# A change to a kernel

A Trainium2 kernel in raw Bass. Each change is traced through the code before it is run; then its result is given, and at the end why.

## The inputs

From the reference program:

~~~python
kernel_name = 'mk_audio_tower_d1_tok_aud1d768_r4_1e7425'
~~~

The reference program's inputs, by name, type and shape:

~~~text
x: float32 [32, 40000]
L0_tok_mel_filters: float32 [40, 51]
L0_tok_dct: float32 [13, 40]
L0_tok_w_proj: float32 [13, 192]
L0_tok_b_proj: float32 [192]
L0_attn_norm1_w: float32 [192]
L0_attn_norm2_w: float32 [192]
L0_attn_wq: float32 [192, 512]
L0_attn_wk: float32 [192, 512]
L0_attn_wv: float32 [192, 192]
L0_attn_wo: float32 [192, 192]
L0_attn_bo: float32 [192]
L0_attn_u_param: float32 [8, 64]
L0_attn_v_param: float32 [8, 64]
L0_attn_w_pos: float32 [8, 64, 32]
L0_attn_w1: float32 [192, 384]
L0_attn_b1: float32 [384]
L0_attn_w2: float32 [384, 192]
L0_attn_b2: float32 [192]
L0_ffn_gate_weight: float32 [16, 192]
L0_ffn_Wg: float32 [16, 768, 192]
L0_ffn_Wu: float32 [16, 768, 192]
L0_ffn_Wd: float32 [16, 192, 768]
L0_ffn_Ws_g: float32 [384, 192]
L0_ffn_Ws_u: float32 [384, 192]
L0_ffn_Ws_d: float32 [192, 384]
~~~

## The kernel

This version passes the check below. Parts that the changes do not touch are left out, as marked.

~~~python
import math
from contextlib import ExitStack
import numpy as np
import concourse.bass as bass
from concourse import mybir
F32 = mybir.dt.float32
F32R = mybir.dt.float32r
ALU = mybir.AluOpType
ACT = mybir.ActivationFunctionType
AX_X = mybir.AxisListType.X
BATCH, AUDIO = 32, 40000
FRAME_LEN, FRAME_STEP = 100, 160
FRAMES = 1 + (AUDIO - FRAME_LEN) // FRAME_STEP
BINS = FRAME_LEN // 2 + 1
MELS, MFCC, D = 40, 13, 192
# ... lines 16 to 18 left out
DFF = 2 * D
# ... lines 20 to 32 left out
NDE = ND + 1
# ... lines 34 to 38 left out
SCALE = 1.0 / math.sqrt(DK)
# ... lines 40 to 69 left out
def tower(nc, w, sh, hx_d, bias_d, h1_d, xs_d, xnT_d, scT_d, sem, n_batch=BATCH):
# ... lines 71 to 75 left out
    with ctx:
# ... lines 77 to 88 left out
        n1w = sb("n1w", [128, 2])
        n2w = sb("n2w", [128, 2])
        b1 = sb("b1", [128, DFF // 128])
# ... lines 92 to 111 left out
        hsp = sb("hsp", [128, 2, 2, FRAMES], F32R)
# ... lines 113 to 137 left out
        gT = sb("gT", [128, DFF // 128, FRAMES])
# ... lines 139 to 151 left out
        tps = pb("tps", [128, 512])
# ... lines 153 to 161 left out
        t_hi = sem("t_hi")
        c_hi = sem("c_hi")
        fr_ld = sem("fr_ld")
        t_mm = sem("t_mm")
        t_ev = sem("t_ev")
        t_ch = sem("t_ch")
        hx_st = sem("hx_st")
        q_mm = sem("q_mm")
# ... lines 170 to 185 left out
        c_mm = sem("c_mm")
        c_ev = sem("c_ev")
# ... lines 188 to 197 left out
        T_USES, C_USES, D_USES, Q_USES = 4, 5, 3, 16
        T_CHAIN, C_CHAIN, D_CHAIN = 13, 6, 8
        QK_SLOT = {0: 0, 2: 1, 4: 2, 6: 3}
        QK_USE = [0, 4, 9, 13]
# ... lines 202 to 204 left out
        R_USE = [2, 3, 7, 8, 11, 12, 14, 15]
# ... lines 206 to 210 left out
        def q_freed(eng, b, use):
            wait(eng, q_ev[use % 2], 2 * (Q_USES // 2 * b + use // 2))
        def q_count(b, use):
            return 2 * (Q_USES // 2 * b + use // 2 + 1)
        def q_evacuated(eng, b, use):
            wait(eng, q_ev[use % 2], q_count(b, use))
        def folded(i, k):
            return (tps, cps)[i][:, k * 128:(k + 1) * 128].rearrange("q (p n) -> q p n", n=N_POS)
# ... lines 219 to 232 left out
        def bank2(ps, n, rows):
            return ps[0:rows, 0:2 * n].rearrange("p (t n) -> p t n", t=2)
        block = ctx.enter_context(nc.Block())
        @block.sync
        def _(sp):
# ... lines 238 to 248 left out
            loads = [
# ... lines 250 to 255 left out
                (n1w[:], w["n1w"]), (n2w[:], w["n2w"]), (b1[:], w["b1"]),
# ... lines 257 to 278 left out
            def body(bt, bq, bb_, bc, bd):
                if bb_ is None and bc is not None:
                    load_shared()
                for s in range(SLOTS):
                    if bt is not None and s == 0:
                        if not isinstance(bt, int) or bt > 0:
                            sp.wait_ge(t_mm, T_USES * bt - 3)
                            load_frames(bt)
                    if bb_ is not None and s + 2 < HEADS:
                        load_bias(bb_, s + 2)
                    br, pair = biases(s, bq, bb_)
# ... lines 290 to 303 left out
                    if bb_ is not None and s == 5:
                        apart(sp, READY, (hx_st, 32 * (bb_ + 1)), (c_xb, bb_))
                        sprayed(sp, hxl[:], hx_d[bass.ds(bb_ * FRAMES, FRAMES), :].rearrange("(t p) n -> p t n", p=TP), hxl_ld)
# ... lines 307 to 322 left out
        def _(pool):
# ... lines 324 to 332 left out
            pool.wait_ge(z_set, 7)
            def vz_copy(b, i):
                apart(pool, READY, (q_ev[0], q_count(b, V_USE[0])), (q_ev[1], q_count(b, V_USE[1])),
                      (pv_mm, HEADS * (b - 1) + 4 * i + 4))
                g.tensor_copy(vz[:, :, QUAD * i:QUAD * i + QUAD, 0:DV], vtmp[:, :, i * KD:(i + 1) * KD].rearrange("p t (h n) -> p t h n", h=4)).then_inc(vz_in, 1)
            def body(bt, bq, bb_, bc, bd):
                for s in range(SLOTS):
                    if bc is not None and s == 0:
                        apart(pool, READY, (r_inv, bc + 1), (inv_mm, bc))
                        g.tensor_copy(rinv_w[:].rearrange("p t h n -> p (t h) n"),
                                      rinv[:].rearrange("p t (h n) -> p (t h) n", n=1).to_broadcast([TP, NT * HEADS, VC])).then_inc(r_wide, 1)
                    if bd is not None and s == 0:
                        apart(pool, READY, (d_ch, D_CHAIN * bd + D_CHAIN))
                        g.tensor_copy(xs[:, :, D:256], xs[:, :, 128:D]).then_inc(x_dup, 1)
                    if bb_ is not None and s == 1:
                        vz_copy(bb_, 1)
                    if bc is not None and s == 1:
                        pool.wait_ge(hxl_ld, 32 * (bc + 1))
                        g.tensor_tensor(hxl[:], hxl[:], bb[:], ALU.add).then_inc(c_hb, 1)
                    if bc is not None and s == 3:
                        pool.wait_ge(c_ch, C_CHAIN * bc + 3)
                        g.tensor_tensor(c_y[:], c_v[:], power[:, 0:NT], ALU.pow).then_inc(c_ch, 1)
                    if bc is not None and s == 4:
                        apart(pool, READY, (c_ch, C_CHAIN * bc + C_CHAIN))
                        g.tensor_tensor(xb[:], x1[:], hxl[:, :, 0:D], ALU.add).then_inc(c_xb, 1)
                    if bc is not None and s == 7:
                        pool.wait_ge(d_ch, D_CHAIN * bc + 5)
                        g.tensor_tensor(d_y[:], d_v[:], power[:, 0:NT], ALU.pow).then_inc(d_ch, 1)
                    if bd is not None and s == 4:
                        pool.wait_ge(d_ev, D_USES * bd + 3)
                        g.dma_start(scT_d[:, bass.ds(bd * FRAMES, FRAMES)], scT[:]).then_inc(scT_st, 16)
                    if bt is not None and s == 5:
                        pool.wait_ge(t_ch, T_CHAIN * bt + 8)
                        g.tensor_tensor(t_y[:], t_v[:], power[:], ALU.pow).then_inc(t_ch, 1)
                    if bq is not None and s == 5:
                        vz_copy(bq, 0)
            rounds(pool, body)
            pool.wait_ge(scT_st, 16 * n_batch)
        @block.scalar
        def _(act):
            a = nc.scalar
            a.preload_act_table_set(EXP_SET)
            act.wait_ge(w_ld, W_LOADS)
            act.wait_ge(z_set, 7)
            for k in range(2):
                a.activation(wsp[:, 2 * k, 0:ALL_COLS], wraw[:, k], ACT.Copy).then_inc(w_hi, 1)
            act.wait_ge(fold_mm, 1)
            for k in range(2):
                for i in range(2):
                    a.activation(pos_cols(slice(0, 128), 2 * k, i), folded(i, k), ACT.Copy).then_inc(w_hi, 1)
            def shared_high():
                act.wait_ge(sh.ld, 16 * 8)
                for i in range(2):
                    a.activation(sh.wsp[:, i, 0], sh.wraw[:, i, 0], ACT.Copy).then_inc(sh.w_hi, 1)
                    a.activation(sh.wsp[:, i, 2], sh.wraw[:, i, 1], ACT.Copy).then_inc(sh.w_hi, 1)
                act.wait_ge(sh.x_ld[0], 48)
                for k in range(2):
                    a.activation(sh.xsp[:, 0, 0, k], sh.xraw[:, 0, k], ACT.Copy).then_inc(sh.x_hi, 1)
            def body(bt, bq, bb_, bc, bd):
                if bc is None and bd is not None:
                    shared_high()
                for s in range(SLOTS):
                    if bt is not None and s == 4 or bc is not None and s == 6:
                        tables_stale = True
                    else:
                        tables_stale = False
                    if bq is not None and s - 1 in QK_SLOT:
                        p = QK_SLOT[s - 1]
                        act.wait_ge(q_mm, Q_USES * bq + QK_USE[p] + 1)
                        ps = bank2(qps[QK_USE[p] % 2], FRAMES, 128)
                        wait(act, s_mm, HEADS * (bq - 1) + 2 * p + 2)
                        a.activation(qu[:, p], ps[:, 0], ACT.Identity, bias=ucol[:, p:p + 1]).then_inc(q_ev[QK_USE[p] % 2], 1)
                        a.activation(kk[:, p], ps[:, 1], ACT.Copy).then_inc(q_ev[QK_USE[p] % 2], 1)
                    if bc is not None and s == 1:
                        act.wait_ge(inv_mm, bc + 1)
                        wait(act, ot_ev, bc)
                        a.activation(inv_b[:], tps[:, 0:NK * FRAMES].rearrange("p (k n) -> p k n", k=NK), ACT.Copy).then_inc(inv_ev, 1)
                    br, pair = biases(s, bq, bb_)
                    if br is not None:
                        for h in (2 * pair, 2 * pair + 1):
# ... lines 413 to 423 stand in the diff
                            act.wait_ge(s_add, 2 * n + t + 1)
                            if t == 0:
                                wait(act, pt_mm, n - 1)
                                if s == 0:
# ... lines 428 to 433 stand in the diff
                    if bc is not None and s == 3:
                        b0 = C_CHAIN * bc
                        act.wait_ge(c_ev, C_USES * bc + 1)
                        a.activation(junk[:], x1[:, 0], ACT.Square, accum_out=ss[:, 0:1]).then_inc(c_ch, 1)
                        act.wait_ge(c_ch, b0 + 1)
                        a.activation(junk[:], x1[:, 1], ACT.Square, accum_out=ss[:, 1:2]).then_inc(c_ch, 1)
                    if bt is not None and s == 3:
                        act.wait_ge(t_mm, T_USES * bt + 2)
                        a.activation(logmel[0:MELS], tps[0:MELS, 0:FRAMES], ACT.Ln, bias=tiny[:, 0:1]).then_inc(t_ev, 1)
                    if bc is not None and s == 4:
                        act.wait_ge(c_mm, C_USES * bc + 2)
                        ps = bank2(cps, FRAMES, 128)
                        for k in range(2):
                            a.activation(h2sp[:, 0, k], ps[:, k], ACT.Copy, scale=n2w[:, k:k + 1]).then_inc(c_hi, 1)
                    if bt is not None and s == 4:
                        act.wait_ge(t_mm, T_USES * bt + 3)
                        wait(act, hx_st, 32 * bt)
                        a.activation(hx[:, :, 0:D], bank2(tps, D, TP), ACT.Copy).then_inc(t_ev, 1)
                    if bc is not None and s == 5:
                        act.wait_ge(c_mm, C_USES * bc + 3)
# ... lines 454 to 468 stand in the diff
            v = nc.vector
            dve.wait_ge(w_ld, W_LOADS)
            dve.wait_ge(z_set, 7)
            v.tensor_copy(bz[:], braw[:]).then_inc(ini, 1)
            for k, half in ((0, slice(0, 128)), (1, slice(64, 128))):
                dve.wait_ge(w_hi, k + 1)
                v.tensor_tensor(wsp[half, 1 + k, 0:ALL_COLS], wraw[half, k], wsp[half, 2 * k, 0:ALL_COLS].bitcast(F32), ALU.subtract).then_inc(ini, 1)
            dve.wait_ge(fold_mm, 1)
            v.tensor_copy(cq[:], qps[0][:, 0:PAIRS]).then_inc(ini, 1)
            v.tensor_copy(wmel[0:MELS], qps[1][0:MELS, 0:D]).then_inc(ini, 1)
            dve.wait_ge(w_hi, 6)
            for k, half in ((0, slice(0, 128)), (1, slice(64, 128))):
                for i in range(2):
                    v.tensor_tensor(pos_cols(half, 1 + k, i), folded(i, k)[half], pos_cols(half, 2 * k, i).bitcast(F32), ALU.subtract).then_inc(ini, 1)
            def pt_copy(b, h):
                if b is not None:
                    n = HEADS * b + h
                    dve.wait_ge(pt_mm, n + 1)
                    wait(dve, pv_mm, HEADS * b + h - h % QUAD)
                    v.tensor_copy(ptsb[:, h % QUAD], ptps[:]).then_inc(pt_ev, 1)
            def shared_low():
                for i in range(2):
                    for k, half in ((0, slice(0, 128)), (1, slice(64, 128))):
                        dve.wait_ge(sh.w_hi, 2 * i + k + 1)
                        v.tensor_tensor(sh.wsp[half, i, 1 + k], sh.wraw[half, i, k], sh.wsp[half, i, 2 * k].bitcast(F32), ALU.subtract).then_inc(sh.w_lo, 1)
                for k in range(2):
                    dve.wait_ge(sh.x_hi, k + 1)
                    v.tensor_tensor(sh.xsp[:, 0, 1, k], sh.xraw[:, 0, k], sh.xsp[:, 0, 0, k].bitcast(F32), ALU.subtract).then_inc(sh.x_lo, 1)
            def body(bt, bq, bb_, bc, bd):
                if bc is None and bd is not None:
                    shared_low()
                for s in range(SLOTS):
                    if bb_ is not None:
                        n = HEADS * bb_ + s
                        apart(dve, READY, (s_mm, n + 1), (bsk_ld[s % 4], 32 * (2 * bb_ + s // 4 + 1)),
                              (p_exp, 2 * (n - 1)))
                        for t in range(NT):
                            v.tensor_tensor_reduce(out=ssb[:, s % 2, t], in0=sps[s % 2][:, t], in1=bsk[:, s % 4, t],
                                                   scale=-SCALE, scalar=3.0e38, op0=ALU.add, op1=ALU.min,
                                                   accum_out=mx[:, s % 2, t:t + 1]).then_inc(s_add, 1)
                    if bc is not None and s == 0:
                        dve.wait_ge(p_exp, 2 * HEADS * (bc + 1))
                        wait(dve, r_wide, bc)
                        v.reciprocal(rinv[:].rearrange("p t h -> p (t h)"), rs[:].rearrange("p t h -> p (t h)")).then_inc(r_inv, 1)
                    if bc is not None and s == 3:
                        dve.wait_ge(c_mm, C_USES * bc + 1)
                        dve.wait_ge(c_hb, bc + 1)
                        v.tensor_tensor(x1[:], bank2(cps, D, TP), hxl[:, :, D:2 * D], ALU.add).then_inc(c_ev, 1)
                    if bd is not None and s == 1:
                        dve.wait_ge(d_mm, D_USES * bd + 1)
                        wait(dve, c_st, 80 * bd)
                        v.tensor_copy(xnT[:], bank2(cps, FRAMES, KD)).then_inc(d_ev, 1)
                    if bq is not None and s in QW_SLOT:
                        use = QW_USE[QW_SLOT[s]]
                        done = 4 * bq + 2 * QW_SLOT[s]
                        halves = slice(0, 64), slice(64, 128)
                        dve.wait_ge(q_mm, Q_USES * bq + use + 1)
                        for i in range(2):
                            p = 2 * QW_SLOT[s] + i
                            v.tensor_scalar(qw[halves[i], i], qps[use % 2][halves[i], 0:FRAMES], cq[halves[i], p:p + 1], None, ALU.add).then_inc(qw_hi, 1)
                        for i in range(2):
                            p = 2 * QW_SLOT[s] + i
                            dve.wait_ge(qw_hi, done + i + 1)
                            v.scalar_tensor_tensor(out=qw[halves[1 - i], i], in0=qps[use % 2][halves[i], 0:FRAMES], scalar=cq[halves[i], p:p + 1],
                                                   in1=qw[halves[i], i].bitcast(F32), op0=ALU.add, op1=ALU.subtract).then_inc(q_ev[use % 2], 1)
                    if bc is not None and s == 7:
                        dve.wait_ge(c_mm, C_USES * bc + 5)
                        dve.wait_ge(c_xb, bc + 1)
                        wait(dve, c_st, 80 * bc)
                        v.tensor_tensor(h1[:], bank2(cps, D, TP), xb[:], ALU.add).then_inc(c_ev, 1)
                    if s == 0:
# ... lines 540 to 545 stand in the diff
                        for t in range(NT):
                            v.bn_stats(c_stats[:, t], h1[:, t]).then_inc(d_ch, 1)
                        apart(dve, READY, (d_ch, b0 + 2))
                        for t in range(NT):
                            v.bn_aggr(c_mv[:, t], c_stats[:, t]).then_inc(d_ch, 1)
                        dve.wait_ge(d_ch, b0 + 4)
                        v.tensor_scalar(d_v[:], c_mv[:, :, 1], EPS, None, ALU.add).then_inc(d_ch, 1)
                    if bd is not None and s == 0:
                        b0 = D_CHAIN * bd
                        dve.wait_ge(d_ch, b0 + 6)
                        for t in range(NT):
                            v.tensor_scalar(xs[:, t, 0:D], h1[:, t], c_mv[:, t, 0:1], d_y[:, t:t + 1], ALU.subtract, ALU.mult).then_inc(d_ch, 1)
                    if bq is not None and s == 3:
                        for t in range(NT):
                            dve.wait_ge(q_mm, Q_USES * bq + V_USE[t] + 1)
                            if t == 0:
                                wait(dve, vz_in, 2 * bq)
                            v.tensor_copy(vtmp[:, t], qps[V_USE[t] % 2][0:TP, 0:D]).then_inc(q_ev[V_USE[t] % 2], 2)
                    if bc is not None and s == 1:
                        dve.wait_ge(pv_mm, HEADS * (bc + 1))
                        wait(dve, c_mm, C_USES * (bc - 1) + 1)
                        dve.wait_ge(inv_ev, bc + 1)
                        v.tensor_tensor(otsb[:], otps[:], inv_b[:], ALU.mult).then_inc(ot_ev, 1)
                    if bd is not None and s == 2:
                        dve.wait_ge(d_ev, D_USES * bd + 2)
                        v.tensor_scalar(sige[:], sige[:], 1.0, None, ALU.add).then_inc(c_sg, 1)
                        dve.wait_ge(c_sg, 2 * bd + 1)
                        v.reciprocal(xs[:, :, 256:SROW], sige[:]).then_inc(c_sg, 1)
                    if bc is not None and s == 3:
                        dve.wait_ge(c_ch, C_CHAIN * bc + 2)
                        v.tensor_scalar(c_v[:], ss[:], 1.0 / D, EPS, ALU.mult, ALU.add).then_inc(c_ch, 1)
                    if bd is not None and s == 3:
                        dve.wait_ge(d_mm, D_USES * bd + 3)
                        wait(dve, scT_st, 16 * bd)
                        v.tensor_copy(scT[:], cps[0:EXPERTS, 0:FRAMES]).then_inc(d_ev, 1)
                    if bc is not None and s == 3:
                        dve.wait_ge(c_ch, C_CHAIN * bc + 4)
                        for t in range(NT):
                            v.tensor_scalar(h2n[:, t, 0:D], x1[:, t], c_y[:, t:t + 1], None, ALU.mult)
                            v.tensor_scalar(h2n[:, t, D:256], x1[:, t, 128:D], c_y[:, t:t + 1], None, ALU.mult).then_inc(c_ch, 1)
                    if bc is not None and s == 4:
                        ps = bank2(cps, FRAMES, 128)
                        dve.wait_ge(c_hi, 2 * (bc + 1))
                        for k in range(2):
                            ins = v.scalar_tensor_tensor(out=h2sp[:, 1, k], in0=ps[:, k], scalar=n2w[:, k:k + 1], in1=h2sp[:, 0, k].bitcast(F32),
                                                         op0=ALU.mult, op1=ALU.subtract)
                        ins.then_inc(c_ev, 1)
                    if bt is not None and s == 5:
                        b0 = T_CHAIN * bt
                        dve.wait_ge(t_ev, T_USES * bt + 3)
                        for t in range(NT):
                            v.bn_stats(t_stats[:, t], hx[:, t, 0:D]).then_inc(t_ch, 1)
                        apart(dve, READY, (t_ch, b0 + 2))
                        for t in range(NT):
                            v.bn_aggr(t_mv[:, t], t_stats[:, t]).then_inc(t_ch, 1)
                        dve.wait_ge(t_ch, b0 + 4)
                        v.tensor_scalar(t_v[:, 0:NT], t_mv[:, :, 1], EPS, None, ALU.add).then_inc(t_ch, 1)
                        dve.wait_ge(t_ch, b0 + 5)
                        v.reciprocal(t_inv[:], t_v[:, 0:NT]).then_inc(t_ch, 1)
                        dve.wait_ge(t_ch, b0 + 6)
                        v.tensor_tensor(t_inv[:], t_inv[:], t_mv[:, :, 1], ALU.mult).then_inc(t_ch, 1)
                        dve.wait_ge(t_ch, b0 + 7)
                        v.tensor_scalar(t_v[:, NT:2 * NT], t_inv[:], EPS, None, ALU.add).then_inc(t_ch, 1)
                    if bt is not None and s == 6:
                        b0 = T_CHAIN * bt
                        wait(dve, hx_st, 32 * bt)
                        dve.wait_ge(t_ch, b0 + 9)
                        for t in range(NT):
                            v.tensor_scalar(hx[:, t, D:2 * D], hx[:, t, 0:D], t_mv[:, t, 0:1], t_y[:, t:t + 1], ALU.subtract, ALU.mult).then_inc(t_ch, 1)
                    if bt is not None and s == 6:
                        b0 = T_CHAIN * bt
                        for t in range(NT):
# ... lines 618 to 630 stand in the diff
            m = nc.tensor.matmul
            pe.wait_ge(w_ld, W_LOADS)
            for p in range(PAIRS):
                for k in range(2):
                    for i in range(2):
                        rows = slice(64 * i, 64 * i + 64)
                        m(folded(i, k)[:, p], wqT[rows, p, k * 128:(k + 1) * 128], wpz[rows, p, 0, i], start=True, stop=True)
            m(qps[1][0:MELS, 0:D], dct[:], wproj[:], start=True, stop=True)
            for p in range(PAIRS):
                ins = m(qps[0][:, p:p + 1], wpz[:, p].rearrange("d r i n -> d (r i n)"), vcol[:, p:p + 1], start=True, stop=True)
            ins.then_inc(fold_mm, 1)
            pe.wait_ge(ini, 9)
            pe.wait_ge(z_set, 7)
            def transposes(ps, src, s):
                rows = ps.shape[0]
                for k in range(NK):
                    for t in range(NT):
                        ins = nc.tensor.transpose(ps[:, k, t * TP:(t + 1) * TP], src[:, t, k * rows:(k + 1) * rows], ident[0:TP, 0:TP])
                ins.then_inc(s, 1)
            def natural(ps, lhsT, rhs, s):
                nk = rhs.shape[1]
                for t in range(NT):
                    for k in range(nk):
                        ins = m(ps[:, t], lhsT[:, k, t * TP:(t + 1) * TP], rhs[:, k], start=k == 0, stop=k == nk - 1)
                ins.then_inc(s, 1)
            def pair_scores(b, p):
                q_evacuated(pe, b, QK_USE[p])
                wait(pe, s_add, 2 * (HEADS * b + 2 * p))
                for t in range(NT):
                    for i in range(2):
                        rows = slice(64 * i, 64 * i + 64)
                        ins = m(sps[i][:, t], qu[rows, p, t * TP:(t + 1) * TP], kk[rows, p], start=True, stop=True)
                        if t == NT - 1:
                            ins.then_inc(s_mm, 1)
            def probs_T(b, h):
                if b is not None:
                    n = HEADS * b + h
                    pe.wait_ge(p_exp, 2 * n + 2)
                    wait(pe, pt_ev, n)
                    for j in range(NT):
                        for t in range(NT):
                            ins = nc.tensor.transpose(ptps[:, j, t * TP:(t + 1) * TP], prob[:, h % 2, t, j * TP:(j + 1) * TP], ident[0:TP, 0:TP])
                    ins.then_inc(pt_mm, 1)
            def row_inverses(bq, b):
                if b is not None:
                    pe.wait_ge(r_wide, b + 1)
                    if bq is not None:
                        pe.wait_ge(t_ev, T_USES * (bq + 1))
                    wait(pe, inv_ev, b)
                    for k in range(NK):
                        for t in range(NT):
                            each = rinv_w[:, t, QUAD * k:QUAD * k + QUAD].rearrange("p h n -> p (h n)")
                            ins = nc.tensor.transpose(tps[:, k * FRAMES + t * TP:k * FRAMES + (t + 1) * TP], each, ident[0:TP, 0:TP])
                    ins.then_inc(inv_mm, 1)
            def quad_values(b, k):
                if b is not None:
                    pe.wait_ge(vz_in, 2 * b + 1 + k)
                    if k == 0:
                        wait(pe, ot_ev, b)
                    pe.wait_ge(pt_ev, HEADS * b + QUAD * (k + 1))
                    for j in range(NT):
                        for i in range(QUAD):
                            ins = m(otps[VC * i:VC * i + VC, k], vz[:, j, QUAD * k + i], ptsb[:, i, j], start=j == 0, stop=j == NT - 1)
                            if j == NT - 1:
                                ins.then_inc(pv_mm, 1)
            def qk(b, p):
                q_freed(pe, b, QK_USE[p])
                if p == 0:
                    pe.wait_ge(t_ev, T_USES * (b + 1))
                ps = bank2(qps[QK_USE[p] % 2], FRAMES, 128)
                for i in range(2):
                    col = i * HEADS * DK + p * 128
                    for k, (wk, xp, xk) in enumerate(PARTS):
                        ins = m(ps[:, i], wsp[:, wk, col:col + 128], hsp[:, xp, xk], start=k == 0, stop=k == len(PARTS) - 1)
                ins.then_inc(q_mm, 1)
            def body(bt, bq, bb_, bc, bd):
                for s in range(SLOTS):
                    if bq is not None and s in QW_SLOT:
                        use = QW_USE[QW_SLOT[s]]
                        q_freed(pe, bq, use)
                        col = ALL_COLS + 128 * QW_SLOT[s]
                        for k, (wk, xp, xk) in enumerate(PARTS):
                            ins = m(qps[use % 2][:, 0:FRAMES], wsp[:, wk, col:col + 128], hsp[:, xp, xk], start=k == 0, stop=k == len(PARTS) - 1)
                        ins.then_inc(q_mm, 1)
                    if bb_ is not None and s % 2 == 0:
                        pair_scores(bb_, s // 2)
                    br, pair = biases(s, bq, bb_)
                    if br is not None:
                        for h in (2 * pair, 2 * pair + 1):
# ... lines 720 to 722 left out
                            ps = bank2(qps[R_USE[h] % 2], NDE, TP)
                            for t in range(NT):
                                ins = m(ps[:, t], qw[:, pair % 2, t * TP:(t + 1) * TP], bz[:, h % 2], start=True, stop=True)
                            ins.then_inc(q_mm, 1)
                    if s == 0:
                        probs_T(bc, HEADS - 1)
                    if s > 0:
                        probs_T(bb_, s - 1)
# ... lines 731 to 734 left out
                    if bd is not None and s == 0:
                        pe.wait_ge(d_ch, D_CHAIN * bd + D_CHAIN)
                        pe.wait_ge(c_ev, C_USES * bd + 5)
                        transposes(bank2(cps, FRAMES, KD), xs[:, :, 0:D], d_mm)
                    if s == 0:
                        row_inverses(bq, bc)
                    if bt is not None and s == 1:
                        wait(pe, t_ev, T_USES * bt)
# ... lines 743 to 745 left out
                        m(tps[0:2 * BINS, 0:FRAMES], dft[:], frames[:], start=True, stop=True).then_inc(t_mm, 1)
# ... lines 747 to 749 left out
                    if bt is not None and s == 2:
                        pe.wait_ge(t_ev, T_USES * bt + 1)
                        m(tps[0:MELS, 0:FRAMES], mel[:], sq[:], start=True, stop=True).then_inc(t_mm, 1)
                    if bq is not None and s == 2:
                        qk(bq, 1)
                    if bc is not None and s == 2:
# ... lines 756 to 758 left out
                        natural(bank2(cps, D, TP), otsb, wo, c_mm)
                    if bq is not None and s == 3:
                        for t in range(NT):
                            q_freed(pe, bq, V_USE[t])
                            for k, (wk, xp, xk) in enumerate(PARTS):
                                ins = m(qps[V_USE[t] % 2][0:TP, 0:D], hsp[:, xp, xk, t * TP:(t + 1) * TP], wsp[:, wk, slice(*COLS["wv"])], start=k == 0, stop=k == len(PARTS) - 1)
                            ins.then_inc(q_mm, 1)
                    if bd is not None and s == 3:
                        pe.wait_ge(c_sg, 2 * bd + 2)
                        if bc is not None:
                            pe.wait_ge(c_ev, C_USES * bc + 1)
# ... lines 770 to 772 left out
                    if bt is not None and s == 4:
                        pe.wait_ge(t_ev, T_USES * bt + 2)
                        ps = bank2(tps, D, TP)
                        for t in range(NT):
                            ins = m(ps[:, t], logmel[:, t * TP:(t + 1) * TP], wmel[:], start=True, stop=True)
                        ins.then_inc(t_mm, 1)
                    if bc is not None and s == 4:
# ... lines 780 to 782 left out
                        pe.wait_ge(c_ev, C_USES * bc + 1)
                        transposes(bank2(cps, FRAMES, 128), h2n, c_mm)
                    if bq is not None and s == 4:
                        qk(bq, 2)
                    if s == 4:
                        quad_values(bb_, 0)
                    if bc is not None and s == 5:
                        pe.wait_ge(c_ev, C_USES * bc + 2)
                        ps = bank2(cps, FRAMES, 128)
                        for j in range(DFF // 128):
                            col = COLS["w1"][0] + j * 128
                            if j == 2 and bt is not None:
                                pe.wait_ge(t_ev, T_USES * bt + 3)
                            for k, (wk, xp, xk) in enumerate(PARTS):
                                ins = m(ps[:, j] if j < 2 else tps[:, 0:FRAMES], wsp[:, wk, col:col + 128], h2sp[:, xp, xk], start=k == 0, stop=k == len(PARTS) - 1)
                            if j > 0:
                                ins.then_inc(c_mm, 1)
                    if bq is not None and s == 6:
                        qk(bq, 3)
                    if bc is not None and s == 6:
                        pe.wait_ge(c_ev, C_USES * bc + 4)
                        natural(bank2(cps, D, TP), gT, w2, c_mm)
                    if bt is not None and s == 7:
                        pe.wait_ge(t_ch, T_CHAIN * bt + T_CHAIN)
                        pe.wait_ge(t_ev, T_USES * bt + 3)
                        transposes(bank2(tps, FRAMES, 128), h1n, t_mm)
# ... lines 809 to 845 left out
def feed_forward(nc, w, sh, h1_d, xnT_d, scT_d, xs_d, idx_d, out_d, sem, n_exp=EXPERTS):
# ... lines 847 to 855 left out
    HALF = CAPACITY // 2
    HT = HALF // TP
    with ctx:
        ident = sb("ident", [128, 128])
        before = sb("before", [128, 128])
# ... lines 861 to 901 left out
        tps = tp[:, 0:HALF].rearrange("p (t n) -> p t n", n=TP)
# ... lines 903 to 920 left out
        t_hi = sem("e_t_hi")
# ... lines 922 to 929 left out
        t_mm = sem("e_t_mm")
        t_ev = sem("e_t_ev")
# ... lines 932 to 995 left out
                    for dst, src in ((before[:], w["before"]), (ident[:], w["ident"]), (iota[:], w["iota"]), (row[:], w["row"]), (tile[:], w["tile"])):
# ... lines 997 to 1017 left out
        def _(pool):
            g = nc.gpsimd
            last = pool.to_reg(TOKENS - 1)
            def gather(e):
                apart(pool, (c_ld, 80), (ig_ld, 16 * (e + 1)), (t_mm, TR * e), (sc_ev, e))
# ... lines 1023 to 1038 left out
        def _(act):
            a = nc.scalar
            def high(c, par):
                act.wait_ge(x_ld[par], 24 * (c - par) + 48)
                wait(act, s_h_ev, MS * (c - 1))
                for k in range(2):
                    a.activation(s_xsp[:, par, 0, k], s_xraw[:, par, k], ACT.Copy).then_inc(x_hi, 1)
            def weights_high(e):
                act.wait_ge(wgu_ld, 96 * (e + 1))
                wait(act, gu_mm, 2 * UNITS * e)
                for i in range(2):
                    a.activation(wsp[:, i, 0], wraw[:, i, 0], ACT.Copy).then_inc(w_hi, 1)
                    a.activation(wsp[:, i, 2], wraw[:, i, 1], ACT.Copy).then_inc(w_hi, 1)
            def rows_high(e, j):
                act.wait_ge(t_mm, TR * e + j + 1)
                k, half = j % 2, j // 2
                a.activation(xsp[:, 0, k, half * HALF:(half + 1) * HALF], tps.rearrange("p t n -> p (t n)"), ACT.Copy).then_inc(t_hi, 1)
# ... lines 1056 to 1083 left out
        def _(dve):
# ... lines 1085 to 1101 left out
            def gated(c, par, m):
# ... lines 1103 to 1106 left out
                v.tensor_tensor(s_hT[:, m], sg[:, (MS * par + m) % 2], ups[(MS * par + m) % 2][:], ALU.mult).then_inc(s_h_ev, 1)
            def low(c, par):
                for k in range(2):
                    dve.wait_ge(x_hi, 2 * c + k + 1)
                    v.tensor_tensor(s_xsp[:, par, 1, k], s_xraw[:, par, k], s_xsp[:, par, 0, k].bitcast(F32), ALU.subtract).then_inc(x_lo, 1)
# ... lines 1112 to 1117 left out
            def one_hots(e, step):
# ... lines 1119 to 1127 left out
                if step == 2:
                    dve.wait_ge(hot, HOT * e + 2)
                    v.tensor_scalar(val[:, :, 0], flat, row[:, 0:1], None, ALU.mult).then_inc(hot, 1)
                if step == 3:
                    v.tensor_tensor(val[:, :, 1], flat, tile[:].rearrange("p (a n) -> p a n", n=1).to_broadcast([TP, BLOCKS * SPLIT, LO]), ALU.mult).then_inc(hot, 1)
            def list_out(e):
# ... lines 1134 to 1143 left out
                v.scalar_tensor_tensor(out=lsti[:], in0=both[:, LO:2 * LO], scalar=float(TP), in1=both[:, 0:LO], op0=ALU.mult, op1=ALU.add).then_inc(l_ev, 1)
            def rows_in(e, j):
                dve.wait_ge(t_mm, TR * e + j + 1)
                k, half = j % 2, j // 2
                dve.wait_ge(t_hi, TR * e + j + 1)
                part = slice(half * HALF, (half + 1) * HALF)
                v.tensor_tensor(xsp[:, 1, k, part], tps.rearrange("p t n -> p (t n)"), xsp[:, 0, k, part].bitcast(F32), ALU.subtract).then_inc(t_ev, 1)
            def weights_low(e, j):
# ... lines 1152 to 1154 left out
                v.tensor_tensor(wsp[half, i, 1 + k], wraw[half, i, k], wsp[half, i, 2 * k].bitcast(F32), ALU.subtract).then_inc(w_lo, 1)
# ... lines 1156 to 1159 left out
            def route(c, place):
                t = thr[:].bitcast(F32)
                half = BLOCKS // 2
                if c == SEARCH:
# ... lines 1164 to 1168 left out
                    if place == 2:
                        dve.wait_ge(r_mm, 1)
                        v.tensor_scalar(need[:], kps, -1.0, float(CAPACITY), ALU.mult, ALU.add).then_inc(r_ch, 1)
# ... lines 1172 to 1174 left out
                if c == SEARCH + 1:
                    if place == 0:
                        dve.wait_ge(r_mm, 2)
                        v.tensor_tensor(need[:], need[:], kps, ALU.subtract).then_inc(r_ch, 1)
                        dve.wait_ge(r_ch, 5)
                        v.scalar_tensor_tensor(out=eq, in0=run, scalar=need[:], in1=eq, op0=ALU.is_le, op1=ALU.mult).then_inc(r_ch, 1)
# ... lines 1181 to 1186 left out
                if c == SEARCH + 2:
                    if place == 0:
# ... lines 1189 to 1191 left out
                        v.scalar_tensor_tensor(out=run, in0=run, scalar=off[:], in1=hit, op0=ALU.add, op1=ALU.mult).then_inc(r_ch, 1)
# ... lines 1193 to 1257 left out
            def body(e, more, lists):
                for n in range(UNITS):
# ... lines 1260 to 1263 left out
                    v.tensor_tensor(hT[:, m, half * HALF:(half + 1) * HALF], sg[:, n % 2], ups[n % 2][:], ALU.mult).then_inc(h_ev, 1)
                    if lists and n >= UNITS - 2 * HOT and n % 2 == 0:
                        one_hots(e + 2, (n - UNITS + 2 * HOT) // 2)
                for j in range(DN):
# ... lines 1268 to 1274 left out
                    for i in range(2):
                        t = 2 * j + i
                        ins = v.tensor_scalar(y[:, t], dps[j % 2][:, i], gsc[:, t:t + 1], None, ALU.mult)
# ... lines 1278 to 1285 left out
        def _(pe):
# ... lines 1287 to 1300 left out
            def rows_T(e, j):
# ... lines 1302 to 1304 left out
                wait(pe, t_ev, TR * e + j)
                for t in range(HT):
                    ins = nc.tensor.transpose(tps[:, t], xg[:, half * HT + t, k * 128:(k + 1) * 128], ident[0:TP, 0:TP])
                ins.then_inc(t_mm, 1)
# ... lines 1309 to 1334 left out
            def chunk(c, par):
                pe.wait_ge(x_lo, 2 * (c + 1))
                search = not isinstance(c, int) or c < SEARCH
                for m in range(MS):
                    n = MS * c + m
                    b = (MS * par + m) % 2
                    for i, (ps, s) in enumerate(((gps[b], s_g_ev), (ups[b], s_h_ev))):
                        wait(pe, s, n - 1)
                        for k, (wk, xp, xk) in enumerate(PARTS):
                            ins = m_(ps[:], s_wsp[:, i, wk, m * 128:(m + 1) * 128], s_xsp[:, par, xp, xk], start=k == 0, stop=k == 4)
# ... lines 1345 to 1367 left out
            def body(e, more, lists):
                pe.wait_ge(w_lo, WSP * (e + 1))
                pe.wait_ge(t_ev, TR * (e + 1))
                for n in range(UNITS):
                    m, half = n % ME, n // ME
                    for i, (ps, s) in enumerate(((gps, g_ev), (ups, h_ev))):
                        wait(pe, s, UNITS * e + n - 1)
                        for k, (wk, xp, xk) in enumerate(PARTS):
                            ins = m_(ps[n % 2][:], wsp[:, i, wk, m * 128:(m + 1) * 128], xsp[:, xp, xk, half * HALF:(half + 1) * HALF], start=k == 0, stop=k == 4)
# ... lines 1377 to 1417 left out
def layout(i):
    a, f, t = "L0_attn_", "L0_ffn_", "L0_tok_"
    framed = i["x"][:, :FRAMES * FRAME_STEP].reshape(BATCH, FRAMES, FRAME_STEP)[:, :, :FRAME_LEN]
    return {
# ... lines 1422 to 1427 left out
        "n1w": np.stack([i[a + "norm1_w"][:128], np.tile(i[a + "norm1_w"][128:], 2)], 1), "n2w": np.stack([i[a + "norm2_w"][:128], np.tile(i[a + "norm2_w"][128:], 2)], 1),
        "b1": i[a + "b1"].reshape(DFF // 128, 128).T,
# ... lines 1430 to 1446 left out
~~~

## The check

Each version is built for the chip and then run in the instruction-level simulator with its race detector on. The run must end, and the outputs must be finite and agree with the reference within bounds. A version can fail by a data race, a semaphore race, a deadlock, NaN or inf, wrong values, a read of memory that it has not written, or a refusal by the build. The simulator fills memory that was never written with NaN and refuses most reads of bytes that still belong to an earlier tile.

## Change 1, to the kernel above

~~~diff
--- before.py
+++ after.py
@@ -413,11 +413,23 @@
                             act.wait_ge(q_mm, Q_USES * br + R_USE[h] + 1)
                             wait(act, r_st[h % 2], 32 * (4 * br + h // 2))
                             a.activation(rsb[:, h % 2], bank2(qps[R_USE[h] % 2], NDE, TP)[:, :, 0:ND], ACT.Copy).then_inc(q_ev[R_USE[h] % 2], 2)
+                    if bc is not None and s == 6:
+                        act.wait_ge(c_mm, C_USES * bc + 4)
+                        a.activation(gT[:, 2], tps[:, 0:FRAMES], ACT.Gelu, bias=b1[:, 2:3]).then_inc(c_ev, 1)
                     if tables_stale:
                         a.preload_act_table_set(EXP_SET)
                     if bd is not None and s == 2:
                         act.wait_ge(d_mm, D_USES * bd + 2)
                         a.activation(sige[:], cps[0:TP, 0:NT * EXPERTS].rearrange("p (t n) -> p t n", t=NT), ACT.Exp, scale=-1.0).then_inc(d_ev, 1)
+                    def model_high():
+                        act.wait_ge(t_mm, T_USES * bt + 4)
+                        if bq is not None:
+                            act.wait_ge(q_mm, Q_USES * bq + QK_USE[-1] + 1)
+                        ps = bank2(tps, FRAMES, 128)
+                        for k in range(2):
+                            a.activation(hsp[:, 0, k], ps[:, k], ACT.Copy, scale=n1w[:, k:k + 1]).then_inc(t_hi, 1)
+                    if bb_ is None and bt is not None and s == 7:
+                        model_high()
                     if bb_ is not None:
                         n = HEADS * bb_ + s
                         for t in range(NT):
@@ -428,6 +440,8 @@
                                     wait(act, r_inv, bb_)
                             a.activation(prob[:, s % 2, t], ssb[:, s % 2, t], ACT.Exp, bias=mx[:, s % 2, t:t + 1],
                                          scale=-1.0, accum_out=rs[:, t, s:s + 1]).then_inc(p_exp, 1)
+                            if t == 0 and bt is not None and s == 7:
+                                model_high()
                     if bt is not None and s == 1:
                         act.wait_ge(t_mm, T_USES * bt + 1)
                         a.activation(sq[:], tps[0:2 * BINS, 0:FRAMES], ACT.Square).then_inc(t_ev, 1)
@@ -454,15 +468,6 @@
                         ps = bank2(cps, FRAMES, 128)
                         a.activation(gT[:, 0], ps[:, 0], ACT.Gelu, bias=b1[:, 0:1])
                         a.activation(gT[:, 1], ps[:, 1], ACT.Gelu, bias=b1[:, 1:2]).then_inc(c_ev, 1)
-                        act.wait_ge(c_mm, C_USES * bc + 4)
-                        a.activation(gT[:, 2], tps[:, 0:FRAMES], ACT.Gelu, bias=b1[:, 2:3]).then_inc(c_ev, 1)
-                    if bt is not None and s == 7:
-                        act.wait_ge(t_mm, T_USES * bt + 4)
-                        if bq is not None:
-                            act.wait_ge(q_mm, Q_USES * bq + QK_USE[-1] + 1)
-                        ps = bank2(tps, FRAMES, 128)
-                        for k in range(2):
-                            a.activation(hsp[:, 0, k], ps[:, k], ACT.Copy, scale=n1w[:, k:k + 1]).then_inc(t_hi, 1)
             rounds(act, body)
         @block.vector
         def _(dve):
@@ -540,6 +545,13 @@
                         pt_copy(bc, HEADS - 1)
                     if s > 0:
                         pt_copy(bb_, s - 1)
+                    if bt is not None and s == 7:
+                        ps = bank2(tps, FRAMES, 128)
+                        dve.wait_ge(t_hi, 2 * (bt + 1))
+                        for k in range(2):
+                            ins = v.scalar_tensor_tensor(out=hsp[:, 1, k], in0=ps[:, k], scalar=n1w[:, k:k + 1], in1=hsp[:, 0, k].bitcast(F32),
+                                                         op0=ALU.mult, op1=ALU.subtract)
+                        ins.then_inc(t_ev, 1)
                     if bc is not None and s == 7:
                         b0 = D_CHAIN * bc
                         dve.wait_ge(c_ev, C_USES * bc + 5)
@@ -618,13 +630,6 @@
                             dve.wait_ge(t_ch, b0 + 10 + t)
                             v.tensor_scalar(h1n[:, t, 0:D], hx[:, t, D:2 * D], t_y[:, NT + t:NT + t + 1], None, ALU.mult)
                             v.tensor_scalar(h1n[:, t, D:256], hx[:, t, D + 128:2 * D], t_y[:, NT + t:NT + t + 1], None, ALU.mult).then_inc(t_ch, 1)
-                    if bt is not None and s == 7:
-                        ps = bank2(tps, FRAMES, 128)
-                        dve.wait_ge(t_hi, 2 * (bt + 1))
-                        for k in range(2):
-                            ins = v.scalar_tensor_tensor(out=hsp[:, 1, k], in0=ps[:, k], scalar=n1w[:, k:k + 1], in1=hsp[:, 0, k].bitcast(F32),
-                                                         op0=ALU.mult, op1=ALU.subtract)
-                        ins.then_inc(t_ev, 1)
             rounds(dve, body)
         @block.tensor
         def _(pe):
~~~

### Trace

1. Hunks in order.
 - ACT, slot 6: the `gT[:, 2]` Gelu arrives (wait `c_mm` +4, read of `tps`, increment of `c_ev`), placed after the rsb copies and before `if tables_stale`.
 - ACT: `model_high()` is defined (waits on `t_mm` +4 and `q_mm`; reads `tps`, writes `hsp[:, 0, k]`, increments `t_hi`). It is called directly when `bb_ is None`.
 - ACT: it is otherwise called after exp t=0 of slot 7.
 - ACT: both old copies are removed.
 - DVE: the `hsp[:, 1, k]` block with its `t_hi` wait and `t_ev` increment moves before the `d_ch` chain of slot 7.
 - DVE: the old copy at the end of slot 7 is removed.

2. Counts of `c_ev` per round (C_USES = 5): x1 is 1, h2sp low 2, Gelu 1 is 3, Gelu 2 is 4, h1 is 5. Could the later Gelu let 5 overtake 4? PE executes `pe.wait_ge(c_ev, C_USES * bc + 4)` before the `natural` that raises `c_mm` to +5, and DVE's h1 waits for that. For bc = 0 the values are 4, then 5; for bc = 10 they are 54, then 55. The order is fixed.

3. Is `tps` overwritten before the delayed Gelu 2 reads it? PE writes it at slot 5 (j == 2). Its next printed write is the slot 7 transposes, or in a round without bt the next `row_inverses`. Both follow PE's slot 6 wait for `c_ev` +4, which only Gelu 2's completion can satisfy. That also keeps PE and ACT out of this bank together. Natural's write to `cps` sits behind the same wait, so Gelu 0 and 1 have finished reading, ACT being a strict FIFO.

4. Can ACT fail to reach Gelu 2? Ahead of it in slot 6 stand only rsb copies, waiting on `q_mm` and `r_st`. PE issues the slot 6 bias matmuls before `natural`, and its `qk(bq, 3)` needs evacuations (`q_ev`) from earlier uses, which ACT does before Gelu 2. PE's `probs_T(bb_, 5)` needs slot 5 exps, already issued. PE's j = 2 matmul needs h2sp and `t_ev` +3, both from slot 4. No cycle appears in the printed lines; lines 720 to 722 are left out.

5. Activation tables: slot 5 ends with Gelu 0 and 1, slot 6 has Copy, Gelu 2, then `a.preload_act_table_set(EXP_SET)` and the exps. The Trainium skill's ScalarE page says copy appears in every set, so the intervening copies disturb nothing, and the preload still follows the last Gelu. In slot 7 `model_high` between two exps is also Copy.

6. Call coverage: `bb_ is None` and the call inside `if bb_ is not None` are exclusive, and `t == 0` fires once. Each bt gives two `t_hi` increments: 2 after bt = 0, 20 after bt = 9, matching `2 * (bt + 1)`. The closure is called in its own iteration, so bt and bq are current.

7. Does ACT's wait for `t_mm` +4 before exp t=1 close a cycle? PE's slot 7 work ahead of the transposes is `probs_T(bb_, 6)`, needing `p_exp` 2(8b+6)+2 = 16b+14, the slot 6 exps. Slot 7's second exp raises it to 16b+16, first needed by `probs_T(bc, 7)` in the next slot 0. The transposes need `t_ch` 13: slot 5 gives 8, the Pool power 9, DVE slot 6 gives 10 to 13. All precede slot 7.

8. Does DVE's earlier `t_hi` wait block something ACT needs? Exp t=0 needs `s_add` 2n+1, raised at the start of DVE slot 7, where both t are issued. `pt_copy(bb_, 6)` and h1 also precede the wait. What follows it is the `d_ch` chain; its printed consumers are Pool's slot 7 power, DVE and Pool in slot 0, and PE's slot 0 transposes. None stands before PE's slot 7 transposes. The sync lines for stores are left out and decide nothing here.

9. Hazards on `hsp`: PE's last reader in round bq is `qk(bq, 3)`, use 13, and ACT retains `q_mm` +14. DVE's low half follows `t_hi`, so ACT and DVE do not read `tps` together, and the RAW on `hsp[:, 0, k]` is covered. The next PE write to `tps` in `row_inverses` waits for `t_ev` 4(bq+1), the moved DVE increment; `qk` waits for the same value.

10. Moved ahead of the d chain, the DVE block shares no buffer with it: the chain keeps its own `c_ev` +5 wait and uses h1, c_stats, c_mv and d_v. `t_ev` goes 1 to 3 on ACT, 4 on DVE, and the next round's dft waits for `T_USES * bt`. Operands are unchanged, so legality is too.

11. No fault emerges. The riskiest access is Gelu 2's later read of `tps`, closed by PE's `c_ev` +4 wait; the riskiest wait is `t_mm` +4 between the exps, closed by `probs_T` for head 7 coming only in the next slot 0. The forecast is a pass.

Verdict before the run: it passes the check (chance of passing: 93 in 100).

### Result

The version passed the check. It also gave the right result on a Trainium2 chip.

## Why change 1 passed

A near version failed with a data race:

~~~text
PsumBankConflict: PSUM bank conflict (core 0): DVE READ(ps_tps) and the earlier Activation READ(ps_tps) both use PSUM bank 6, partitions 0-31, and nothing orders them: the earlier instruction is Activation instruction #11 and engine DVE is only synchronized with Activation instructions through #10.
Prior Instruction I-1057 : ACT Activation out=[dt.float32r@sb_hsp_set+250:[[1000, 128], [1, 250]]] in=[dt.float32@ps_tps_set+250:[[512, 128], [1, 250]], 0, dt.float32@sb_n1w_set+1:[[2, 128], [1, 1]], 0] func=ActivationFunctionType.Copy  update:S[t_hi]++1
[cut]
~~~

From that version to this one (the hunks that bear on the fault; 3 others are left out):

~~~diff
--- before.py
+++ after.py
@@ -544,6 +548,6 @@
                     if bt is not None and s == 7:
                         ps = bank2(tps, FRAMES, 128)
+                        dve.wait_ge(t_hi, 2 * (bt + 1))
                         for k in range(2):
-                            dve.wait_ge(t_hi, 2 * bt + k + 1)
                             ins = v.scalar_tensor_tensor(out=hsp[:, 1, k], in0=ps[:, k], scalar=n1w[:, k:k + 1], in1=hsp[:, 0, k].bitcast(F32),
                                                          op0=ALU.mult, op1=ALU.subtract)
~~~

The place where this could most easily break is the pair of readers of `tps` in slot 7. ACT's two Copies each read one half and each do `.then_inc(t_hi, 1)`; DVE's two subtractions read the same bank. The line that keeps them apart is `dve.wait_ge(t_hi, 2 * (bt + 1))`, placed before DVE's loop, so both Copies are complete before DVE's first read.

The near version waited inside the loop with `2 * bt + k + 1`. At k = 0 that is 2bt+1, met by the first Copy alone, so DVE could read half 0 while ACT still read half 1. The message fits: the earlier Activation #11 reads `ps_tps_set+250` and writes `sb_hsp_set+250`, the k = 1 half since FRAMES is 250, and DVE is synchronized only through #10. The DVE instruction is cut from the print; its k = 0 read is likely.

The halves share no bytes, yet both lie in bank 6. The message gives the checker's rule, and the Trainium skill's PSUM page gives the chip's: two engines must not access one bank and 32-partition quadrant at once, two reads included. This version also gave the right result on a chip; the near version on a chip: not run.

The trace in hindsight. The forecast was right. Step 9 decided it: DVE's low half follows `t_hi`, so ACT and DVE "do not read `tps` together"; step 6 gives the needed count, 2 at bt = 0 and 20 at bt = 9.

Step 4 is false where it says of the evacuations before `qk(bq, 3)` "which ACT does before Gelu 2". Use 13 waits on `q_ev[1]` for 2(8b+6), the six odd uses 1, 3, 5, 7, 9 and 11. Uses 1 and 5 are in neither `QK_USE` nor `R_USE`; DVE's V and `qw` blocks release such uses.

Steps 4 and 7 rest partly on left-out lines such as those holding `QW_SLOT`. The pass settles their deadlock doubt and that of step 8 for the simulated run, and the chip run ended correctly.

To carry over. When a two-engine PSUM evacuation is moved or its wait is split per half, check that the second engine's first read waits for the first engine's last read of that bank and quadrant, even if the halves share no bytes.
